# Rescheduling the per-unit x scaling pipeline (load, magnitude, exponent, scale) and its use of the gi_ps bank in the GRU plus MoE kernel

A Trainium2 kernel in raw Bass, reviewed for correctness before it was run.

## The reference

~~~python
import numpy as np
import jax
import jax.numpy as jnp
def _softmax(x, axis=-1):
    return jax.nn.softmax(x, axis=axis)
def _gelu(x):
    return jax.nn.gelu(x, approximate=True)
def _silu(x):
    return jax.nn.silu(x)
def _sigmoid(x):
    return jax.nn.sigmoid(x)
def _layernorm(x, axis=-1, eps=1e-05):
    m = jnp.mean(x, axis=axis, keepdims=True)
    v = jnp.var(x, axis=axis, keepdims=True)
    return (x - m) / jnp.sqrt(v + eps)
def _scatter_add(tgt, idx, src, axis=0):
    return tgt.at[idx].add(src)
def _segment_sum(src, seg, n):
    return jax.ops.segment_sum(src, seg, n)
kernel_name = 'mk_adaln_ffn_d1_seqx_r4_936328'
def setup_inputs(seed: int=0):
    np.random.seed(seed)
    _w = jnp.asarray
    def _rec_inputs():
        import jax
        import jax.numpy as jnp
        _rk = jax.random.key(seed)
        x = -1.394e-06 + 0.9999 * jax.random.normal(jax.random.fold_in(_rk, 1), (16, 256, 512), jnp.float32)
        _lenS = 256 - jax.random.randint(jax.random.fold_in(_rk, 7), (16,), 0, max(1, 256 // 4) + 1, jnp.int32)
        _lenS2 = 256 - jax.random.randint(jax.random.fold_in(_rk, 8), (16,), 0, max(1, 256 // 4) + 1, jnp.int32)
        cond_2048 = -0.00499425 + 1.0058 * jax.random.normal(jax.random.fold_in(_rk, 11), (16, 512), jnp.float32)
        return (x, cond_2048)
    x, cond_2048 = _rec_inputs()
    def _L0_cond_setup():
        import jax, jax.numpy as jnp
        import numpy as np
        B, T, D = (16, 128, 512)
        key = jax.random.key(seed)
        k0, k1, k2, k3 = jax.random.split(key, 4)
        scale = 1.0 / np.sqrt(D)
        return {'initial_state': jax.random.normal(k0, (B, D), jnp.float32), 'inputs': jax.random.normal(k1, (B, T, D), jnp.float32), 'W_ih': jax.random.normal(k2, (D, 3 * D), jnp.float32) * scale, 'W_hh': jax.random.normal(k3, (D, 3 * D), jnp.float32) * scale, 'b_ih': jnp.zeros((3 * D,), jnp.float32), 'b_hh': jnp.zeros((3 * D,), jnp.float32)}
    _L0_cond_all = _L0_cond_setup()
    _L0_cond_in = {k: v for k, v in _L0_cond_all.items() if k in ('W_ih', 'W_hh', 'b_ih', 'b_hh')}
    del _L0_cond_all
    def _L0_ffn_setup():
        import jax, jax.numpy as jnp
        import numpy as np
        TOP_K = 2
        key = jax.random.key(seed)
        ks = jax.random.split(key, 5)
        B, T, D, E, H = (4, 512, 512, 8, 352)
        s = 1.0 / np.sqrt(D)
        sh = 1.0 / np.sqrt(H)
        return {'x': jax.random.normal(ks[0], (B, T, D), dtype=jnp.float32), 'Wg': jax.random.normal(ks[1], (E, D), dtype=jnp.float32) * s, 'W1': jax.random.normal(ks[2], (E, H, D), dtype=jnp.float32) * s, 'W2': jax.random.normal(ks[3], (E, H, D), dtype=jnp.float32) * s, 'W3': jax.random.normal(ks[4], (E, D, H), dtype=jnp.float32) * sh}
    _L0_ffn_all = _L0_ffn_setup()
    _L0_ffn_in = {k: v for k, v in _L0_ffn_all.items() if k in ('Wg', 'W1', 'W2', 'W3')}
    del _L0_ffn_all
    return {'x': x, 'cond_2048': cond_2048, 'L0_cond_W_ih': _L0_cond_in['W_ih'], 'L0_cond_W_hh': _L0_cond_in['W_hh'], 'L0_cond_b_ih': _L0_cond_in['b_ih'], 'L0_cond_b_hh': _L0_cond_in['b_hh'], 'L0_ffn_Wg': _L0_ffn_in['Wg'], 'L0_ffn_W1': _L0_ffn_in['W1'], 'L0_ffn_W2': _L0_ffn_in['W2'], 'L0_ffn_W3': _L0_ffn_in['W3']}
def reference(x, cond_2048, L0_cond_W_ih, L0_cond_W_hh, L0_cond_b_ih, L0_cond_b_hh, L0_ffn_Wg, L0_ffn_W1, L0_ffn_W2, L0_ffn_W3):
    import jax
    import jax.numpy as jnp
    def _L0_cond_ref(initial_state, inputs, W_ih, W_hh, b_ih, b_hh):
        import jax, jax.numpy as jnp
        import numpy as np
        B, T, D = (16, 128, 512)
        def cell(h, x):
            gi = x @ W_ih + b_ih
            gh = h @ W_hh + b_hh
            i_r, i_z, i_n = jnp.split(gi, 3, axis=-1)
            h_r, h_z, h_n = jnp.split(gh, 3, axis=-1)
            r = jax.nn.sigmoid(i_r + h_r)
            z = jax.nn.sigmoid(i_z + h_z)
            n = jnp.tanh(i_n + r * h_n)
            h_new = (1.0 - z) * n + z * h
            return (h_new, h_new)
        xs = jnp.swapaxes(inputs, 0, 1)
        _, hs = jax.lax.scan(cell, initial_state, xs)
        return jnp.swapaxes(hs, 0, 1)
    def _L0_ffn_ref(x, Wg, W1, W2, W3):
        import jax, jax.numpy as jnp
        import numpy as np
        TOP_K = 2
        E = Wg.shape[0]
        scores = jnp.einsum('btd,ed->bte', x, Wg)
        topk_s, topk_i = jax.lax.top_k(scores, TOP_K)
        probs = jax.nn.softmax(topk_s, axis=-1)
        onehot = (topk_i[..., None] == jnp.arange(E)).astype(x.dtype)
        w = jnp.einsum('btk,btke->bte', probs, onehot)
        y = jnp.zeros_like(x)
        for e in range(E):
            h = jax.nn.silu(jnp.einsum('btd,hd->bth', x, W1[e])) * jnp.einsum('btd,hd->bth', x, W2[e])
            y = y + w[..., e:e + 1] * jnp.einsum('bth,dh->btd', h, W3[e])
        return y
    x = x + _L0_ffn_ref(_L0_cond_ref(cond_2048, x, L0_cond_W_ih, L0_cond_W_hh, L0_cond_b_ih, L0_cond_b_hh), L0_ffn_Wg, L0_ffn_W1, L0_ffn_W2, L0_ffn_W3)
    return x
_drawn_inputs = setup_inputs
def setup_inputs(seed=0):
    import zlib
    import numpy as np
    out = dict(_drawn_inputs(seed))
    spreads = {'L0_cond_b_ih': (0.0, 0.1), 'L0_cond_b_hh': (0.0, 0.323)}
    factors = {'cond_2048': 3.616}
    for name, (base, spread) in spreads.items():
        noise = np.random.default_rng([zlib.crc32(name.encode()), seed]).standard_normal(out[name].shape)
        drawn = base * np.exp(spread * noise) if base else spread * noise
        out[name] = jnp.asarray(drawn.astype(out[name].dtype))
    for name, factor in factors.items():
        out[name] = (out[name] * factor).astype(out[name].dtype)
    return out
~~~

## The kernel before

This version passed the check below.

Parts that the change does not touch are left out, as marked.

~~~python
import itertools
from contextlib import ExitStack
import concourse.bass as bass
from concourse import mybir
F32 = mybir.dt.float32
F32R = mybir.dt.float32r
F16 = mybir.dt.float16
I32 = mybir.dt.int32
U32 = mybir.dt.uint32
ALU = mybir.AluOpType
ACT = mybir.ActivationFunctionType
AX_X = mybir.AxisListType.X
RMAX = bass.bass_isa.ReduceOp.max
P = 128
def gru_moe_kernel(nc, x_feat, x_tok, h0_feat, w_hh, b_feat, w_gate, w_units, w_inproj, out):
    CHUNKS, _, K, CHUNK_TOK = x_feat.shape
    B = h0_feat.shape[2]
    D = K * P
    M = 3 * K
    E = w_gate.shape[2]
    UNITS = w_units.shape[0]
    HE = UNITS * P // E
    WI = w_inproj.shape[0]
    MW = M // WI
    NTOK = CHUNKS * CHUNK_TOK
    T = NTOK // B
    BS = 4
    BTOK = BS * B
    UNITS_X = NTOK // P
    GS = P // B
    GROUPS = NTOK // P
    CAP = NTOK
    SLOTS = CAP // P
    DUMMY = E * SLOTS
    TILES = (2 * NTOK + E * (P - 1)) // P
    FULL = -((E * (P - 1) - 2 * NTOK) // P)
    NOBODY = 1 << 20
    HB = 3
    PARTS = ((0, 0), (0, 1), (1, 0))
    assert GS == 8 and E == 8 and HE == 352 and TILES == 71 and FULL == 57
    FIRST = 52
    CYCLE = 4
    MAIN_TILES = (T - FIRST) // CYCLE
    MAG_AT = ((-1, -1, 0), (1, 2, 6), (7, 8, 12), (13, 14, 18), (19, 20, 24), (25, 26, 30), (31, 32, 32),
              (41, 40, 39))
    HIGH_AT = tuple((6 * e + 3, 6 * e + 4, 6 * e + 5) for e in range(6)) + ((36, 37, 38), (44, 46, 48))
    ORDER = ((0, 1, 2),) * 6 + ((0, 2, 1), (1, 0, 2))
    LOW_AT = tuple(tuple((6 * e + 4 + 2 * i, 6 * e + 5 + 2 * i) for i in range(3)) for e in range(5))
    LOW_AT += (((34, 34), (35, 35), (36, 36)), ((37, 37), (38, 38), (39, 39)), ((45, 45), (47, 47), (49, 49)))
    RAW_SLOT = (7, 5, 6, 7, 5, 6, 7, 7)
    RAW_AFTER = {3: 0, 4: 1, 5: 2, 6: 3}
    LAST_RAW_AT = (39, 38, 20)
    def lows(e, w):
        return 6 * e + 2 * (ORDER[e].index(w) + 1)
    OUT_AT = tuple(range(4, 50, 3))
    def base(j):
        return FIRST + CYCLE * j
    def stage(j):
        return (j + 7) // 2 if j < FULL else GROUPS
    BLOCKS = T // BS
    EARLY = 12
    HALF, GATE = M // 2, M // 3
    BATCHES = [(0, 0, HALF, 0, 0), (0, HALF, M, 1, 0)]
    for i in range(1, BLOCKS):
        if i > EARLY:
            BATCHES += [(i, 0, HALF, 0, 2), (i, HALF, M, 1, 3)]
        elif i % 2:
            BATCHES += [(i, 0, GATE, 1, 0), (i, GATE, 2 * GATE, 1, 1), (i, 2 * GATE, M, 0, 2)]
        else:
            BATCHES += [(i, s * M // BS, (s + 1) * M // BS, 1 - s % 2, s) for s in range(BS)]
    MADE = [sum(b[0] <= i for b in BATCHES) for i in range(BLOCKS)]
    def batches_upto(i, m):
        return 1 + min(n for n, b in enumerate(BATCHES) if b[0] == i and b[2] >= m)
    def bank_taken(n, bank):
        return max([k + 1 for k in range(n) if BATCHES[k][3] == bank], default=0)
    def batch_at(t):
        i, s = divmod(t, BS)
        return [("G", n) for n, b in enumerate(BATCHES) if b[0] == i + 1 and b[4] == s]
    def x_low_at(t):
        return t % GS == (3 if t < BS * EARLY else 5)
    def blocks(t):
        work = [("P1", e) for e in range(E) if t == max(MAG_AT[e]) + 1]
        work += [("P2", e) for e in range(E) if t == max(MAG_AT[e]) + 2]
        if t // GS + 1 < UNITS_X and t % GS < 2:
            work += [("X1" if t % GS == 0 else "X2", t // GS + 1)]
        work += batch_at(t)
        j, s = divmod(t - FIRST, CYCLE)
        if j >= 0:
            before = [], [("D0", j - 1)], [("D1", j - 1)], []
            work += ([("A", j)], [("B", j)], [], [])[s] + (before[s] if j else [])
        if t >= FIRST - 3 and s == 1:
            work += [("E", j + 1)]
        g, s = divmod(t - GS, GS)
        ranked = 4 if t < BS * EARLY else 3
        if t == T - 1:
            work += [("A", MAIN_TILES)]
        soon = g == LAST - 1
        if g >= 0 and s in (2 - soon, ranked - soon):
            work += [("R1" if s == 2 - soon else "R2", g)]
        return work
    LAST = GROUPS - 1
    main = [b for t in range(T) for b in blocks(t)]
    tail = [("R1", LAST)]
    for j in range(MAIN_TILES, TILES):
        if j > MAIN_TILES:
            tail += [("A", j)]
        if j + 1 < TILES:
            tail += [("E", j + 1)]
# ... lines 109 to 117 left out
    ROUTED_BEFORE_A, BATCH_BEFORE_B, B_BEFORE_BATCH = {}, {}, {}
    routed, odd_batch, tile_b, tile_a = 0, 1, 0, 0
    A_BEFORE_R = {}
# ... lines 121 to 134 left out
    GRU = "R HN R_HN N_PRE Z N_H Z_NH H_HI H_NEW H_LO".split()
    FFN = "GATE HID MAG EXP UP_SCALE DOWN_SCALE HID_LO".split()
    ROUTE = "SCORE TOP INDEX INDEX_F HOT_0 HOT_1 PAIRS GAP RANK COUNT PICK POS POS_I BASE".split()
# ... lines 138 to 141 left out
    def route(g, name):
        return len(ROUTE) * g + ROUTE.index(name) + 1
    def behind_n(t):
        return 3 * t + 2
    UP1, UP2, UP3 = 0, 2 * K * HE, 4 * K * HE
    WCOLS = UP3 + 2 * HB * D
    SLOT = WCOLS // 2
    RAW2, RAW3 = K * HE, 2 * K * HE
    with ExitStack() as ctx:
        def sb(name, shape, dt=F32):
            return ctx.enter_context(nc.sbuf_tensor(name, shape, dt))
        def ps(name, shape, dt=F32):
            return ctx.enter_context(nc.psum_tensor(name, shape, dt))
        def sem(name):
            return ctx.enter_context(nc.semaphore(name))
# ... lines 157 to 186 left out
        xs = sb("xs", [P, 2, K, P], F16)
        gi = sb("gi", [P, 2, M, BTOK])
        xgt = sb("xgt", [P, 4 * D], F16)
        spare = wexp[:].rearrange("p e n -> p (e n)").bitcast(F32)
# ... lines 191 to 195 left out
        WORK = 4 * D
        work = sb("work", [P, WORK // 4 + 2 * HE + HB * P])
        cols = [0]
        def part(n):
            cols[0] += n
            return work[:, cols[0] - n:cols[0]]
        ysc_0 = part(D)
        sig = part(HE)
# ... lines 204 to 218 left out
        def x_slot(j):
            return 0 if j < MAIN_TILES else 1 + (j - MAIN_TILES) % 3
        def g_slot(j):
            return 0 if j < MAIN_TILES else 1 + (j - MAIN_TILES) % 4
        def t_slot(j):
            return 0 if j < MAIN_TILES else 1 + (j - MAIN_TILES) % 2
        def h_slot(j):
            return 0 if j < MAIN_TILES else (j - MAIN_TILES) % 2
        def y_slot(j):
            return 0 if j < MAIN_TILES else (j + 1 - MAIN_TILES) % 3
        asum = sb("asum", [P, 2])
        hexp = sb("hexp", [P, 1])
# ... lines 231 to 247 left out
        RING = 8
# ... lines 249 to 281 left out
        h_tok = nc.dram_tensor("h_tok", [NTOK, 2 * D], F16, kind="Internal").ap()
        meta = nc.dram_tensor("meta", [(DUMMY + 1) * P, 2], F32, kind="Internal").ap()
# ... lines 284 to 288 left out
        b_ps = ps("b_ps", [P, 512])
        gi_ps = ps("gi_ps", [P, 512])
        y_ps = ps("y_ps", [P, 512])
        turned_ps = ps("turned_ps", [P, 1024], F16)
        BATCH_BANKS = (gi_ps, b_ps)
        GI_BATCHES = len(BATCHES)
        def route_ps(g):
            return a_ps if g < LAST else gi_ps
        small_loaded = sem("small_loaded")
        whh_loaded = [sem(f"whh_loaded_{k}") for k in range(K)]
# ... lines 299 to 325 left out
        x_spread = sem("x_spread")
        x_scaled = sem("x_scaled")
        x_hi = sem("x_hi")
        x_lo = sem("x_lo")
# ... lines 330 to 338 left out
        gi_mm = sem("gi_mm")
        gi_taken = sem("gi_taken")
        gates_open = sem("gates_open")
        r_seeded = sem("r_seeded")
        n_seeded = sem("n_seeded")
        z_seeded = sem("z_seeded")
        gh_ready = sem("gh_ready")
        gru_ops = sem("gru_ops")
        sig_r = sem("sig_r")
# ... lines 348 to 375 left out
        SC_W, SC_H, SC_G, SC_PW, SC_PH, SC_PG, SC_IH, SC_INV, SC_GAP = range(9)
        SC_SEED, SC_MINUS = 10, 11
        def scale(i):
            return sc[:, i:i + 1]
        def inverse(j, i):
            return tsc[:, j % RING, i:i + 1]
        def h_parts(t):
            g, s = divmod(t, GS)
            return hlog[:, g % 2, :, :, s * B:(s + 1) * B]
        def raw_in(e, w):
            if e == E - 1:
                return (place(7, RAW3, RAW3 + RAW2), place(7, 0, RAW2), work[:, 0:HB * D])[w]
            return place(RAW_SLOT[e], *((0, RAW2), (RAW2, RAW3), (RAW3, SLOT))[w])
        def split_out(e, w, i):
            at, size = ((UP1, UP2 // 2), (UP2, UP2 // 2), (UP3, HB * D))[w]
            return wexp[:, e, at + i * size:at + (i + 1) * size]
        def weights(e, w, i):
            at, size = ((UP1, UP2 // 2), (UP2, UP2 // 2), (UP3, HB * D))[w]
            return wexp[:, bass.ds(e, 1), at + i * size:at + (i + 1) * size]
        def wi_raw(p):
            n = MW * K * P
            return spare[:, 2 * SLOT + p * n:2 * SLOT + (p + 1) * n]
        RAW_DMAS = [[16 * n for n in (u, u, HB)] for u in
                    (((e + 1) * HE - 1) // P - e * HE // P + 1 for e in range(E))]
        TURNED = y_ps[0:3, 0:P]
        SPREAD = y_ps[:, P:P + 3]
        X_TURNED = gi_ps[0:1, HALF * BTOK:HALF * BTOK + P]
        X_SPREAD = gi_ps[:, 0:1]
        ACT_HIGHS = 2
        N_CONSTS, N_SETUP = 15, 59
        block = ctx.enter_context(nc.Block())
        @block.sync
        def _(sp):
            def load_x(u):
                c, at = divmod(u * P, CHUNK_TOK)
                if u:
                    sp.wait_ge(x_lo, u)
                sp.dma_start(x_raw[:], x_feat[c][:, :, at:at + P]).then_inc(x_loaded, 16)
            def load_units(e, w):
                got = raw_loaded[e][w]
                if w < 2:
                    up = raw_in(e, w).rearrange("p (k h) -> p k h", k=K)
                    r = e * HE
                    while r < (e + 1) * HE:
                        u, r0 = divmod(r, P)
                        n = min(P - r0, (e + 1) * HE - r)
                        sp.dma_start(up[:, :, r - e * HE:r - e * HE + n],
                                     w_units[u][:, w * K * P:(w + 1) * K * P].rearrange("p (c h) -> p c h", h=P)
                                     [:, :, r0:r0 + n]).then_inc(got, 16)
                        r += n
                    return
# ... lines 427 to 477 left out
            def turn_rows(g):
                sp.wait_ge(gru_ops, gru(GS * g + GS - 1, "H_LO"))
                if g:
                    sp.wait_ge(h_stored, 16 * g)
                sp.wait_ge(x_mag, min(g + 3, UNITS_X))
                sp.dma_start_transpose(xrow[:].rearrange("p (c f) -> p c f", f=P),
                                       hlog[:, g % 2].rearrange("p k i t -> p (k i t)")).then_inc(rows_turned, 16)
            def store_rows(g):
                sp.wait_ge(rows_turned, 16 * (g + 1))
                sp.dma_start(h_tok[g * P:(g + 1) * P], xrow[:]).then_inc(h_stored, 16)
            load_x(0)
            sp.dma_start(h_now[:, 1], h0_feat).then_inc(small_loaded, 16)
            sp.dma_start(bias[:], b_feat).then_inc(small_loaded, 16)
            sp.dma_start(wg_raw[:], w_gate).then_inc(small_loaded, 16)
            for k in range(K):
                sp.dma_start(whh_raw[:, k], w_hh[:, k]).then_inc(whh_loaded[k], 16)
            for p in range(WI):
                sp.dma_start(wi_raw(p), w_inproj[p]).then_inc(wi_loaded[p], 16)
            sp.wait_ge(wi_loaded[WI - 1], 16)
            load_x(1)
            sp.wait_ge(consts, 2)
            for e in range(3):
                for w in range(3):
                    load_units(e, w)
            sp.wait_ge(filled, 1)
            sp.dma_start(meta.rearrange("(p n) c -> p (n c)", p=P), filler[:]).then_inc(meta_filled, 16)
            for t in range(T):
                if t % GS == (4 if t < BS * EARLY else 6) and t // GS + 2 < UNITS_X:
                    load_x(t // GS + 2)
                load_raw(t)
                if t in OUT_AT:
                    n = NTOK // len(OUT_AT)
                    i = OUT_AT.index(t)
                    dst, src = (v[i * n:(i + 1) * n].rearrange("(a b) d -> b a d", b=GS) for v in (out, x_tok))
                    sp.dma_start(dst, src).then_inc(out_ready, 16)
                if t % GS == 1 and t >= GS:
                    turn_rows(t // GS - 1)
                if t % GS == 3 and t >= GS:
                    store_rows(t // GS - 1)
                for j in range(MAIN_TILES):
                    if t == base(j) - CYCLE:
                        sp.wait_ge(gh_ready, behind_n(t))
                        take_up(j)
                    elif t == base(j) - 2:
                        turn_gathered(j)
                    elif t == base(j) + 3 and j < MAIN_TILES - 1:
                        turn_hidden(j)
                if t == T - 6:
                    take_up(MAIN_TILES)
                    take_up(MAIN_TILES + 1)
                elif t == T - 3:
                    turn_gathered(MAIN_TILES)
                elif t == T - 2:
# ... lines 531 to 545 left out
        def _(pool):
            G = nc.gpsimd
# ... lines 548 to 552 left out
            def gather(j):
# ... lines 554 to 560 left out
                elif j:
                    pool.wait_ge(gathered_turned[(j - 1) % 4], 16 * ((j - 1) // 4 + 1))
                else:
                    pool.wait_ge(prep_mag, 3 * E)
                pool.indirect_dma_start(
# ... lines 566 to 568 left out
            def add_rows(j):
                pool.wait_ge(y_taken, j + 1)
                if j:
                    pool.wait_ge(y_added, 16 * j)
                else:
                    pool.wait_ge(out_ready, 16 * len(OUT_AT))
                pool.indirect_dma_start(
# ... lines 576 to 587 left out
            def grow(g):
                grown = scan[:, 0, E + 1:2 * E + 1]
                if g < GROUPS:
# ... lines 591 to 594 left out
                    chain(G.tensor_tensor(fill[:], fill[:], done[:], ALU.add))
                else:
                    chain(G.tensor_scalar(grown, fill[:], 0.0, None, ALU.is_gt))
                for i in range(3):
# ... lines 599 to 633 left out
            for t in range(T):
                for j in reversed(range(TILES)):
                    if t == (base(j) - 3 if j < MAIN_TILES else T - 4 + 2 * (j - MAIN_TILES)):
                        pool.wait_ge(gh_ready, behind_n(t))
                        gather(j)
                    elif t == base(j) + 8:
                        pool.wait_ge(gh_ready, behind_n(t))
                        add_rows(j)
                g, s = divmod(t - GS, GS)
                if g >= 0 and s == 5 - (g == LAST - 1):
                    pool.wait_ge(gh_ready, behind_n(t))
                    append(g, 0)
                    if g == LAST - 1:
                        append(g, 1)
                    grow(g)
                elif 1 <= g and s == 1:
                    pool.wait_ge(gh_ready, behind_n(t))
                    append(g - 1, 1)
            gather(MAIN_TILES + 2)
# ... lines 653 to 668 left out
        def _(act):
            S = nc.scalar
            def x_magnitude(u):
                act.wait_ge(x_loaded, 16 * (u + 1))
                if u:
# ... lines 674 to 678 left out
            def x_high(u):
                act.wait_ge(x_scaled, u + 1)
                act.wait_ge(gi_mm, MADE[2 * u - 1])
                S.activation(xs[:, 0], x_raw[:], ACT.Copy, scale=x_sc[:]).then_inc(x_hi, 1)
            def wi_magnitude(p):
                act.wait_ge(wi_loaded[p], 16)
                if p:
                    act.wait_ge(wi_mag, p)
                else:
                    act.wait_ge(whh_mag, K)
                S.activation(prep_junk, wi_raw(p), ACT.Abs, accum_out=wi_sum[:, p:p + 1]).then_inc(wi_mag, 1)
# ... lines 690 to 693 left out
            def measure(e, w):
# ... lines 695 to 697 left out
                if n_mag[0]:
                    act.wait_ge(prep_mag, n_mag[0])
                else:
                    act.wait_ge(wi_mag, WI)
                raw = raw_in(e, w)
# ... lines 703 to 730 left out
            def gi_of(t, gate):
                i, at = t // BS, t % BS * B
                if t % BS == 0:
                    act.wait_ge(gi_taken, batches_upto(i, (gate + 1) * GATE))
                return gi[:, i % 2, gate * K:(gate + 1) * K, at:at + B]
            def z_comes_late(t):
                return t % BS == 0 and t // BS > EARLY
            def gru_acts(t):
                act.wait_ge(gru_ops, gru(t, "R"))
# ... lines 740 to 748 left out
                S.activation(zs[:], zpre[:], ACT.Sigmoid, scale=scale(SC_MINUS)).then_inc(sig_z, 1)
                if t + 1 < T and not z_comes_late(t + 1):
                    seed(gz_ps, gi_of(t + 1, 1), z_seeded)
            def gate_sigmoid(j):
# ... lines 753 to 773 left out
            def take_hidden(j):
# ... lines 775 to 777 left out
                elif j >= MAIN_TILES:
                    act.wait_ge(pads_made, 1)
                else:
                    act.wait_ge(d_mm, j)
                S.copy(hidTs[t_slot(j)].rearrange("p c t -> p (c t)"), turned_ps[:, 0:2 * HB * P]
                       ).then_inc(tail_taken, 1)
            def take_y(j):
                act.wait_ge(d_mm, j + 1)
                last = j - 1 if j < MAIN_TILES else j - 3
                if last >= 0 and j not in (MAIN_TILES, MAIN_TILES + 1):
                    act.wait_ge(y_added, 16 * (last + 1))
                S.activation(ysc[y_slot(j)], y_ps[:], ACT.Copy, scale=yscale[:, j % 2:j % 2 + 1]
# ... lines 790 to 796 left out
            S.activation(opening[:], iota_e[:, 0:1], ACT.Sigmoid)
            x_magnitude(0)
            for k in range(K):
                act.wait_ge(whh_loaded[k], 16)
# ... lines 801 to 812 left out
            measure(0, 0)
            wi_high(WI - 1)
            x_magnitude(1)
            measure(0, 1)
            act.wait_ge(setup, N_SETUP)
            act.wait_ge(gates_open, 1)
            seed(gr_ps, gi_of(0, 0), r_seeded)
            seed(gn_ps, bhn[:], n_seeded)
            seed(gz_ps, gi_of(0, 1), z_seeded)
            for t in range(T):
                gru_acts(t)
                j, s = divmod(t - FIRST, CYCLE)
                if j >= 0:
                    if s == 0:
                        gate_sigmoid(j)
                    elif s == 1:
                        magnitude(j)
                    elif s == 2:
                        hidden_hi(j)
                        if j:
                            take_y(j - 1)
                if t >= GS and t % GS == (4 if t < BS * EARLY else 3) - (t // GS == LAST):
                    probabilities(t // GS - 1)
                if t % GS == 6 and t // GS + 2 < UNITS_X:
                    x_magnitude(t // GS + 2)
                if t % GS == (2 if t < BS * EARLY else 4) and t // GS + 1 < UNITS_X:
                    x_high(t // GS + 1)
                prep(t)
                if t + 1 < T and z_comes_late(t + 1):
                    seed(gz_ps, gi_of(t + 1, 1), z_seeded)
            for j in range(MAIN_TILES, TILES):
                gate_sigmoid(j)
                if j == MAIN_TILES:
                    probabilities(LAST)
                    take_hidden(j - 1)
                magnitude(j)
                if j > MAIN_TILES:
                    take_hidden(j - 1)
                hidden_hi(j)
                if j > MAIN_TILES:
                    take_y(j - 2)
            take_y(TILES - 2)
            take_hidden(TILES - 1)
            take_y(TILES - 1)
        @block.vector
        def _(dve):
            V = nc.vector
            n_setup = [0]
            def chain(ins):
# ... lines 862 to 884 left out
            def x_scale(u):
                dve.wait_ge(x_spread, u + 1)
                scales(x_pw[:], x_sc[:], X_SPREAD)
                if u:
                    chain(V.tensor_scalar(gi_inv[:, u % 2:u % 2 + 1], wi_pw[:], 2.0 ** -28, x_pw[:],
                                          ALU.mult, ALU.mult))
                dve.sem_inc(x_scaled, 1)
            def x_low(u):
                dve.wait_ge(x_hi, u + 1)
# ... lines 894 to 909 left out
            def take_batch(n):
                i, first, last, bank, _ = BATCHES[n]
                dve.wait_ge(gi_mm, n + 1)
                V.scalar_tensor_tensor(
                    out=gi[:, i % 2, first:last],
                    in0=BATCH_BANKS[bank][:, 0:(last - first) * BTOK].rearrange("p (m t) -> p m t", t=BTOK),
                    scalar=gi_inv[:, i // 2 % 2:i // 2 % 2 + 1],
                    in1=gi_bias[:, first:last].unsqueeze(2).to_broadcast([P, last - first, BTOK]),
                    op0=ALU.mult, op1=ALU.add).then_inc(gi_taken, 1)
            def low_halves(t):
                for e in range(E):
# ... lines 921 to 931 left out
            def gru_step(t):
                now, new = t % 2, (t + 1) % 2
                i, at = t // BS, t % BS * B
                gi_n = gi[:, i % 2, 2 * K:M, at:at + B]
                parts = h_parts(t)
# ... lines 937 to 940 left out
                def halves(dst, gh):
                    op(V.tensor_reduce(dst, gh[:].rearrange("p k a b -> p k b a"), AX_X, ALU.add))
                dve.wait_ge(gh_ready, 3 * t + 1)
                halves(rpre[:], gr_ps)
                behind_r(t)
                dve.wait_ge(gh_ready, 3 * t + 2)
                halves(hn[:], gn_ps)
                dve.wait_ge(sig_r, t + 1)
                after("HN")
                op(V.tensor_tensor(rh[:], rs[:], hn[:], ALU.mult))
                after("R_HN")
                if t % BS == 0:
                    dve.wait_ge(gi_taken, batches_upto(i, M))
                op(V.scalar_tensor_tensor(out=npre[:], in0=rh[:], scalar=scale(SC_INV), in1=gi_n,
                                          op0=ALU.mult, op1=ALU.add))
                dve.wait_ge(gh_ready, 3 * t + 3)
                halves(zpre[:], gz_ps)
                behind_z(t)
# ... lines 959 to 979 left out
                if e >= 2:
                    dve.wait_ge(prep_hi, 3 * (e - 1))
                    dve.wait_ge(prep_lo, 6 * (e - 1))
                scales(prep_pw[:], prep_sc[:, e % 2], SPREAD)
                dve.sem_inc(prep_scale, 1)
            def expert_table(e):
                V.tensor_scalar(etab[:, e, 0:2], prep_pw[:, 0:2], 2.0 ** -14, scale(SC_IH),
                                ALU.mult, ALU.mult).then_inc(etab_made, 1)
                V.tensor_scalar(etab[:, e, 2:4], prep_pw[:, 2:3].to_broadcast([P, 2]), 2.0 ** -28, None,
                                ALU.mult).then_inc(etab_made, 1)
            def behind_r(t):
                for n in batch_at(t - 1):
                    if t <= BS * EARLY:
                        take_batch(n[1])
                for e in range(E):
                    s = t - max(MAG_AT[e])
                    if s == 1:
                        expert_measure(e)
                    elif s == 2:
                        expert_largest(e)
                    elif s == 3:
                        expert_scale(e)
                if t // GS + 1 < UNITS_X:
                    if t % GS == 0:
                        x_measure(t // GS + 1)
                    elif t % GS == 1:
                        x_largest(t // GS + 1)
                    elif t % GS == 2:
                        x_scale(t // GS + 1)
                g, s = divmod(t - GS, GS)
                if g >= 0 and t < BS * EARLY:
                    if s == 3:
                        rank_scores(g)
                    elif s == 4:
                        mark(g)
                    elif s == 5:
                        take_ranks(g)
            def behind_z(t):
                for e in range(E):
                    if t == max(MAG_AT[e]) + 3:
                        expert_table(e)
                g, s = divmod(t - GS, GS)
                if g >= 0 and t < BS * EARLY:
                    if s == 3:
                        number(g)
                    elif s == 4:
                        pair(g)
            def route_op(g, name, ins, wait=True):
                ins.then_inc(route_ops, 1)
                if wait:
                    dve.wait_ge(route_ops, route(g, name))
# ... lines 1031 to 1165 left out
            for t in range(T):
                gru_step(t)
                if t >= BS * EARLY:
                    for n in batch_at(t):
                        take_batch(n[1])
                j, s = divmod(t - FIRST, CYCLE)
                if j >= 0:
                    if s == 0:
# ... lines 1174 to 1176 left out
                    elif s == 2:
                        hidden_scale(j)
                    else:
                        hidden_lo(j)
                g, s = divmod(t - GS, GS)
                if g >= 0 and t < BS * EARLY:
                    if s == 5:
                        positions(g)
# ... lines 1185 to 1192 left out
                low_halves(t)
                if t // GS + 1 < UNITS_X and x_low_at(t):
                    x_low(t // GS + 1)
            choose(LAST)
# ... lines 1197 to 1207 left out
        def _(pe):
            def recur(t):
                h = h_parts(t - 1 if t else 2 * GS - 1)
                if t:
                    pe.wait_ge(gru_ops, gru(t - 1, "H_HI"))
# ... lines 1213 to 1219 left out
                for j in range(K):
                    for k in range(K):
                        mm = pe.matmul(gr_ps[:, j], whh[:, 0, k, j * P:(j + 1) * P], h[:, k],
                                       start=False, stop=True, skip_group_check=True)
                mm.then_inc(gh_ready, 1)
                for dst, first, seeded in ((gn_ps, 2 * K, n_seeded), (gz_ps, K, z_seeded)):
                    pe.wait_ge(seeded, t + 1)
                    for j in range(K):
                        m = first + j
                        for k in range(K):
                            for i in range(2):
                                mm = pe.matmul(dst[:, j], whh[:, i, k, m * P:(m + 1) * P], h[:, k],
                                               start=False, stop=True, skip_group_check=True)
                    mm.then_inc(gh_ready, 1)
            def project(n):
                i, first, last, bank, _ = BATCHES[n]
                pe.wait_ge(x_lo, i // 2 + 1)
                if bank_taken(n, bank):
                    pe.wait_ge(gi_taken, bank_taken(n, bank))
                if n > 1 and bank and B_BEFORE_BATCH[n]:
                    pe.wait_ge(ffn_ops, ffn(B_BEFORE_BATCH[n] - 1, "HID"))
                if n == 0:
                    pe.wait_ge(x_scaled, 1)
                elif n > 1 and not bank and (i + 1) // 2 < UNITS_X:
                    pe.wait_ge(x_scaled, (i + 1) // 2 + 1)
                at = i % 2 * BTOK
                for m in range(first, last):
                    p, b = divmod(m, MW)
                    if n < 2 and b == 0:
                        pe.wait_ge(wi_lo, p + 1)
                    for c, (x_part, w_part) in enumerate(PARTS):
                        for k in range(K):
                            mm = pe.matmul(BATCH_BANKS[bank][:, (m - first) * BTOK:(m - first + 1) * BTOK],
                                           wih[:, p, w_part, (b * K + k) * P:(b * K + k + 1) * P],
                                           xs[:, x_part, k, at:at + BTOK],
                                           start=(c == 0 and k == 0), stop=(c == 2 and k == K - 1))
                mm.then_inc(gi_mm, 1)
            experts = {}
            def expert_of(j):
                g = stage(j)
                pe.wait_ge(list_ready, g + 1)
                v = pe.value_load(tile_list[j:j + 1, g:g + 1], min_val=0, max_val=DUMMY)
                experts[j] = (v >> 5) & 7
            def up(j, w):
                if w == 0:
                    pe.wait_ge(gathered_turned[j % 4], 16 * (j // 4 + 1))
                    if j:
                        pe.wait_ge(ffn_ops, ffn(j - 1, "GATE"))
                    else:
                        pe.wait_ge(prep_lo, 6 * E)
                    if ROUTED_BEFORE_A[j]:
                        pe.wait_ge(route_ops, route(ROUTED_BEFORE_A[j] - 1, "COUNT"))
                else:
                    if j:
                        pe.wait_ge(ffn_ops, ffn(j - 1, "HID"))
                    pe.wait_ge(gi_taken, BATCH_BEFORE_B[j] + 1)
                dst = (a_ps, b_ps)[w][:, 0:HE]
                for i, (a, b) in enumerate(PARTS):
# ... lines 1278 to 1282 left out
            DOWN = [(i, b) for i in range(3) for b in range(HB)]
            def down(j, todo):
                if todo[0] == DOWN[0]:
                    if j < MAIN_TILES - 1:
                        pe.wait_ge(hid_turned[j % 2], 16 * (j // 2 + 1))
                    else:
                        pe.wait_ge(tail_taken, j - MAIN_TILES + 2)
                    if j:
# ... lines 1291 to 1307 left out
            def scores(g):
# ... lines 1309 to 1312 left out
                if g == LAST:
                    pe.wait_ge(gru_ops, gru(T - 1, "H_LO"))
                    pe.wait_ge(gi_taken, len(BATCHES))
                h = hlog[:, g % 2]
                for i in range(2):
                    for k in range(K):
                        mm = pe.matmul(route_ps(g)[:, 0:2 * E], h[:, k, i],
                                       wg[:, k].rearrange("p e h -> p (e h)"),
                                       start=(i == 0 and k == 0), stop=(i == 1 and k == K - 1))
                mm.then_inc(score_mm, 1)
            def ranks(g):
                pe.wait_ge(route_ops, route(g, "PAIRS"))
                pe.matmul(route_ps(g)[:, 0:E], earlier[:], pairs[:], start=True, stop=True)
                pe.matmul(route_ps(g)[:, E:2 * E], ones[:], pairs[:], start=True, stop=True
                          ).then_inc(rank_mm, 1)
            def turn_exponents(e):
                pe.wait_ge(prep_measured, e + 2)
                if e > 0:
                    pe.wait_ge(prep_scale, e)
                pe.matmul(TURNED, prep_exp[:], ident[:], start=True, stop=True).then_inc(prep_turned, 1)
            def spread_exponents(e):
                pe.wait_ge(prep_topped, e + 2)
                pe.matmul(SPREAD, ones[0:3, :], prep_diag[0:3, :], start=True, stop=True).then_inc(prep_spread, 1)
            def turn_x_exponent(u):
                pe.wait_ge(x_measured, u + 1)
                if u:
                    pe.wait_ge(gi_taken, bank_taken(MADE[2 * u - 2], 0))
                pe.matmul(X_TURNED, x_exp[:], ident[:], start=True, stop=True).then_inc(x_turned, 1)
            def spread_x_exponent(u):
                pe.wait_ge(x_topped, u + 1)
                pe.matmul(X_SPREAD, ones[0:1, :], x_diag[0:1, :], start=True, stop=True).then_inc(x_spread, 1)
            def run(work):
                kind, n = work[0], work[1]
                if kind == "P1":
                    turn_exponents(n)
                elif kind == "P2":
                    spread_exponents(n)
                elif kind == "X1":
                    turn_x_exponent(n)
                elif kind == "X2":
                    spread_x_exponent(n)
                elif kind == "E":
                    expert_of(n)
                elif kind == "A":
                    up(n, 0)
                elif kind == "B":
                    up(n, 1)
                elif kind == "D0":
                    down(n, DOWN[0:5])
                elif kind == "D1":
# ... lines 1363 to 1367 left out
                elif kind == "R2":
                    ranks(n)
                else:
                    project(n)
            pe.wait_ge(setup, N_CONSTS)
# ... lines 1373 to 1394 left out
            for t in range(T):
                recur(t)
                for work in blocks(t):
                    run(work)
            for work in tail:
                run(work)
def kernel(x, cond_2048, L0_cond_W_ih, L0_cond_W_hh, L0_cond_b_ih, L0_cond_b_hh,
           L0_ffn_Wg, L0_ffn_W1, L0_ffn_W2, L0_ffn_W3):
# ... lines 1403 to 1407 left out
    B, T, D = x.shape
    K, M = D // P, 3 * D // P
    E, H, _ = np.asarray(L0_ffn_W1).shape
    STEPS, WI = 32, 4
    CHUNKS, TOK = T // STEPS, STEPS * B
# ... lines 1413 to 1437 left out
    args = [nc.dram_tensor(f"in_{n}", a.shape, mb.dt.from_np(a.dtype), kind="ExternalInput").ap()
            for n, a in arrays.items()]
    y = nc.dram_tensor("out_y", (T * B, D), mb.dt.float32, kind="ExternalOutput").ap()
# ... lines 1441 to 1444 left out
~~~

## The change

Once the FFN tiles run beside the recurrence, the scale of the next x unit is computed two steps later in each group of eight: `x_step` shifts the exponent turn, the spread and the three vector stages, and the load and magnitude of that unit move into the same group. The spread exponent moves to column 384 of `gi_ps`, out of the columns that the input-projection batches write. A bank-0 batch then no longer has to wait for the next unit's scale, so that wait leaves `project`. The exponent turn waits for the previous unit's scale instead of for the bank-0 batches.

~~~diff
--- before.py
+++ after.py
@@ -75,15 +75,17 @@
         return max([k + 1 for k in range(n) if BATCHES[k][3] == bank], default=0)
     def batch_at(t):
         i, s = divmod(t, BS)
         return [("G", n) for n, b in enumerate(BATCHES) if b[0] == i + 1 and b[4] == s]
+    def x_step(t):
+        return t % GS - (0 if t < FIRST + CYCLE else 2)
     def x_low_at(t):
         return t % GS == (3 if t < BS * EARLY else 5)
     def blocks(t):
         work = [("P1", e) for e in range(E) if t == max(MAG_AT[e]) + 1]
         work += [("P2", e) for e in range(E) if t == max(MAG_AT[e]) + 2]
-        if t // GS + 1 < UNITS_X and t % GS < 2:
-            work += [("X1" if t % GS == 0 else "X2", t // GS + 1)]
+        if t // GS + 1 < UNITS_X and x_step(t) in (0, 1):
+            work += [("X1" if x_step(t) == 0 else "X2", t // GS + 1)]
         work += batch_at(t)
         j, s = divmod(t - FIRST, CYCLE)
         if j >= 0:
             before = [], [("D0", j - 1)], [("D1", j - 1)], []
@@ -399,9 +401,9 @@
                     (((e + 1) * HE - 1) // P - e * HE // P + 1 for e in range(E))]
         TURNED = y_ps[0:3, 0:P]
         SPREAD = y_ps[:, P:P + 3]
         X_TURNED = gi_ps[0:1, HALF * BTOK:HALF * BTOK + P]
-        X_SPREAD = gi_ps[:, 0:1]
+        X_SPREAD = gi_ps[:, HALF * BTOK:HALF * BTOK + 1]
         ACT_HIGHS = 2
         N_CONSTS, N_SETUP = 15, 59
         block = ctx.enter_context(nc.Block())
         @block.sync
@@ -501,10 +503,13 @@
                     load_units(e, w)
             sp.wait_ge(filled, 1)
             sp.dma_start(meta.rearrange("(p n) c -> p (n c)", p=P), filler[:]).then_inc(meta_filled, 16)
             for t in range(T):
-                if t % GS == (4 if t < BS * EARLY else 6) and t // GS + 2 < UNITS_X:
+                if t % GS == 4 and t < BS * EARLY:
                     load_x(t // GS + 2)
+                elif t % GS == 0 and t >= FIRST + CYCLE and t // GS + 1 < UNITS_X:
+                    sp.wait_ge(gh_ready, behind_n(t))
+                    load_x(t // GS + 1)
                 load_raw(t)
                 if t in OUT_AT:
                     n = NTOK // len(OUT_AT)
                     i = OUT_AT.index(t)
@@ -832,10 +837,12 @@
                         if j:
                             take_y(j - 1)
                 if t >= GS and t % GS == (4 if t < BS * EARLY else 3) - (t // GS == LAST):
                     probabilities(t // GS - 1)
-                if t % GS == 6 and t // GS + 2 < UNITS_X:
+                if t % GS == 6 and t < BS * EARLY:
                     x_magnitude(t // GS + 2)
+                elif t % GS == 1 and t >= FIRST + CYCLE and t // GS + 1 < UNITS_X:
+                    x_magnitude(t // GS + 1)
                 if t % GS == (2 if t < BS * EARLY else 4) and t // GS + 1 < UNITS_X:
                     x_high(t // GS + 1)
                 prep(t)
                 if t + 1 < T and z_comes_late(t + 1):
@@ -999,13 +1006,13 @@
                         expert_largest(e)
                     elif s == 3:
                         expert_scale(e)
                 if t // GS + 1 < UNITS_X:
-                    if t % GS == 0:
+                    if x_step(t) == 0:
                         x_measure(t // GS + 1)
-                    elif t % GS == 1:
+                    elif x_step(t) == 1:
                         x_largest(t // GS + 1)
-                    elif t % GS == 2:
+                    elif x_step(t) == 2:
                         x_scale(t // GS + 1)
                 g, s = divmod(t - GS, GS)
                 if g >= 0 and t < BS * EARLY:
                     if s == 3:
@@ -1239,10 +1246,8 @@
                 if n > 1 and bank and B_BEFORE_BATCH[n]:
                     pe.wait_ge(ffn_ops, ffn(B_BEFORE_BATCH[n] - 1, "HID"))
                 if n == 0:
                     pe.wait_ge(x_scaled, 1)
-                elif n > 1 and not bank and (i + 1) // 2 < UNITS_X:
-                    pe.wait_ge(x_scaled, (i + 1) // 2 + 1)
                 at = i % 2 * BTOK
                 for m in range(first, last):
                     p, b = divmod(m, MW)
                     if n < 2 and b == 0:
@@ -1335,9 +1340,9 @@
                 pe.matmul(SPREAD, ones[0:3, :], prep_diag[0:3, :], start=True, stop=True).then_inc(prep_spread, 1)
             def turn_x_exponent(u):
                 pe.wait_ge(x_measured, u + 1)
                 if u:
-                    pe.wait_ge(gi_taken, bank_taken(MADE[2 * u - 2], 0))
+                    pe.wait_ge(x_scaled, u)
                 pe.matmul(X_TURNED, x_exp[:], ident[:], start=True, stop=True).then_inc(x_turned, 1)
             def spread_x_exponent(u):
                 pe.wait_ge(x_topped, u + 1)
                 pe.matmul(X_SPREAD, ones[0:1, :], x_diag[0:1, :], start=True, stop=True).then_inc(x_spread, 1)
~~~

## The check

The check is the build for the chip, then a run in the instruction-level simulator with its race detector on. The run must end, and the outputs must be finite and agree with the reference within bounds. The ways it can end:

A. it passes
B. a data race: two accesses to the same memory (SBUF, PSUM or DRAM) that nothing orders, a PSUM bank conflict among them
C. a semaphore race: a wait that different increments can meet, or an increment or clear that is not ordered with a wait and can change what the wait sees
D. deadlock or hang: instructions wait on each other for ever, whether the build finds the cycle, the simulator stops, or the run times out
E. NaN or inf turns up in an output or on the way
F. wrong values: finite, but they differ from the reference by more than the check allows
G. a read of memory that was never written or still holds another tile's data, or an access out of bounds
H. the build refuses the kernel: no space, an operand or instruction that the hardware rules do not allow, or a check of the builder such as low-precision accumulation
I. the chip stops the program with an error

## The review, before the run

Sizes: T=256, GS=8, BS=4, EARLY=12, FIRST+CYCLE=56, UNITS_X=32, HALF*BTOK=384.

**Coverage of units.** Safe.
- Loads: 0 and 1 in setup, 2..7 at t=4..44, 8..31 at t=56..240.
- Magnitudes: 0 and 1 in setup, 2..7 at t=6..46, 8..31 at t=57..241.
- `x_measure`: 1..7 at t=0..48, 8..31 at t=58..242. `x_step` is negative at t%8 of 0 and 1 from t=56, so nothing runs twice.
- Unit 8, in order: load 56, magnitude 57, X1 58, X2 59, scale and high 60, low 61, first batch 62.

**Deadlock.** `turn_rows(6)` at t=57 waits for `x_mag` 9. `x_magnitude(8)` meets it at t=57, and its load is earlier on SP at t=56. The same holds each later group, and `min(g + 3, UNITS_X)` covers the end. Keeping the old `x_scaled` wait in `project` would have hung at t=58, because that scale now comes at t=60; removing it closes that.

**SBUF reuse.** Safe.
- `x_raw`: `load_x` still waits for `x_lo`.
- - `xs`: `x_high` waits for `gi_mm` at `MADE[2u-1]`, whose batches, from t=56, run at t%8 of 2 and 3.
- - `gi_inv` alternates by unit, and `x_scale` has `chain` waits on `setup` before and after the write to it.

**Written bits.** Every group in `gi_ps` opens with start and closes before the next one. X1 followed by a batch clears bits, not data, so `X_TURNED` survives until it is read.

**gi_ps from t=56.** Ordered.
- X1 and then the bank-0 batch run at t%8=2. `take_batch` runs at the end of that vector step, then `x_largest` at 3.
- X2 waits for `x_topped`.
- `x_scale` runs at 4. The next bank-0 batch is at 6, behind `recur`, which waits for `H_HI` of step 5.

**X1 without the `gi_taken` wait.** It still waits for `x_measured`. The vector engine issues that increment after `take_batch` of the earlier bank-0 batch, and `gru_ops` already relies on in-order vector completion. Probably safe.

**gi_ps before t=56: least trust.** Here `x_step` has no shift, so `x_scale(u)` runs in `behind_r(t)` at t = 2, 10, 18, 26, 34, 42 and 50. It reads `X_SPREAD`, column 384 of `gi_ps`. In the same steps `batch_at(t)` yields a bank-0 batch: `(i, 2 * GATE, M, 0, 2)` for odd blocks up to 11, and `(13, 0, HALF, 0, 2)` at t=50. The tensor engine writes columns 0..255 or 0..383 of that bank.

Waits in front of that project at t=10 (u=2, block 3):
- `x_lo` ≥ 2 covers the previous unit.
- `gi_taken` covers block 2's last bank-0 batch, taken in `behind_r(8)`.
- `recur(10)` waits for `H_HI` of step 9.
- The n and z seeds for step 10 come from ACT's step 9.

None follows `x_scale(2)`, which the vector engine runs after `gh_ready` 31. The opposite order is missing too: `x_scale` waits only for `x_spread`, signalled before this batch. At t=2, 26, 34 and 42 an expert exponent matmul adds a wait on vector work, but `behind_r` issues that work before `x_scale`.

The removed line, `pe.wait_ge(x_scaled, (i + 1) // 2 + 1)`, was the only edge.

The columns are disjoint, so no value changes. The Trainium skill's PSUM page says two engines on one bank and quadrant collide even at different columns, and it requires guarding by bank. The older code appears to do so: `turn_exponents` waits for `prep_scale` though `TURNED` and `SPREAD` do not overlap. In time the 64 n and z matmuls probably put the batch after the read, but that is no order. A byte-granular detector would let this pass.

**Numerics and build.** Values are unchanged. `X_SPREAD` is a one-column slice inside the bank.

Chances: A 0.37, B 0.55, C 0.02, D 0.03, E 0.005, F 0.01, G 0.005, H 0.005, I 0.005.

Forecast: B.

## The result

The version failed with a data race.

~~~text
PsumBankConflict: PSUM bank conflict (core 0): PE WRITE(gi_ps) and the earlier DVE READ(gi_ps) both use PSUM bank 5, partitions 0-31, and nothing orders them: the earlier instruction is DVE instruction #108 and engine PE is only synchronized with DVE instructions through #106. Two engines may not access one 2048-byte PSUM bank within the same 32-partition quadrant at the same time, reads included and whether or not their bytes overlap (here partitions 0-127 on DVE and 0-127 on PE): the bank is one single-ported RAM per partition and the hardware does not arbitrate. On trn2 the NEFF runs to completion and NRT reports TRAINIUM_NC_ERROR_TYPE_PSUM_COLLISION (NRT_EXEC_COMPLETED_WITH_ERR, code 1004), a colliding read can return corrupted data and a colliding Activation or DVE write is mostly dropped; measured for every pairing of a PE write, an Activation read or write and a DVE read or write in one block, clean across quadrants and across banks. Order the two with a semaphore wait, or put them on different banks. (neuron-cc's scheduler fences such pairs, in a pass concourse does not run; Tile serializes the accesses to each PSUM bank.)
Prior Instruction I-9927 : DVE TensorScalarPtr wait:S[setup]>=64 out=[dt.int32@x_sc_set:[[1, 128], [1, 1]]] in=[dt.float32@gi_ps_set+384:[[512, 128], [1, 1]], -8388608, 2248146944] op0=AluOpType.mult reverse0=False op1=AluOpType.add reverse1=False apply_transpose=False is_tensor_scalar_addr=False is_scalar_tensor_tensor=False is_tensor_tensor_scan=False negate_second_output=False  update:S[setup]++1
Current Instruction I-19309 :  PE Matmult wait:S[gi_taken]>=1 out=[dt.float32@gi_ps_set:[[512, 128], [1, 64]]] in=[dt.float16@xs_set+64:[[1024, 128], [1, 64]], dt.float16@wih_set+7168:[[12288, 128], [1, 128]]] start_tensor_calc=True stop_tensor_calc=False tile_size=(128, 128) tile_position=(0, 0) 
~~~

## The repair

A later version passed the same check. Against the failing version:

~~~diff
--- before.py
+++ after.py
@@ -396,19 +396,19 @@
             return wexp[:, bass.ds(e, 1), at + i * size:at + (i + 1) * size]
         def wi_raw(p):
             n = MW * K * P
             return spare[:, 2 * SLOT + p * n:2 * SLOT + (p + 1) * n]
         RAW_DMAS = [[16 * n for n in (u, u, HB)] for u in
                     (((e + 1) * HE - 1) // P - e * HE // P + 1 for e in range(E))]
         TURNED = y_ps[0:3, 0:P]
         SPREAD = y_ps[:, P:P + 3]
         X_TURNED = gi_ps[0:1, HALF * BTOK:HALF * BTOK + P]
-        X_SPREAD = gi_ps[:, HALF * BTOK:HALF * BTOK + 1]
+        X_SPREAD = gi_ps[:, 0:1]
         ACT_HIGHS = 2
         N_CONSTS, N_SETUP = 15, 59
         block = ctx.enter_context(nc.Block())
         @block.sync
         def _(sp):
             def load_x(u):
                 c, at = divmod(u * P, CHUNK_TOK)
                 if u:
                     sp.wait_ge(x_lo, u)
@@ -1241,18 +1241,21 @@
             def project(n):
                 i, first, last, bank, _ = BATCHES[n]
                 pe.wait_ge(x_lo, i // 2 + 1)
                 if bank_taken(n, bank):
                     pe.wait_ge(gi_taken, bank_taken(n, bank))
                 if n > 1 and bank and B_BEFORE_BATCH[n]:
                     pe.wait_ge(ffn_ops, ffn(B_BEFORE_BATCH[n] - 1, "HID"))
                 if n == 0:
                     pe.wait_ge(x_scaled, 1)
+                elif n > 1 and not bank and (i + 1) // 2 < UNITS_X:
+                    early = BS * (i - 1) < FIRST + CYCLE
+                    pe.wait_ge(x_scaled, ((i + 1) // 2 if early else i // 2) + 1)
                 at = i % 2 * BTOK
                 for m in range(first, last):
                     p, b = divmod(m, MW)
                     if n < 2 and b == 0:
                         pe.wait_ge(wi_lo, p + 1)
                     for c, (x_part, w_part) in enumerate(PARTS):
                         for k in range(K):
                             mm = pe.matmul(BATCH_BANKS[bank][:, (m - first) * BTOK:(m - first + 1) * BTOK],
                                            wih[:, p, w_part, (b * K + k) * P:(b * K + k + 1) * P],
@@ -1335,19 +1338,19 @@
                 if e > 0:
                     pe.wait_ge(prep_scale, e)
                 pe.matmul(TURNED, prep_exp[:], ident[:], start=True, stop=True).then_inc(prep_turned, 1)
             def spread_exponents(e):
                 pe.wait_ge(prep_topped, e + 2)
                 pe.matmul(SPREAD, ones[0:3, :], prep_diag[0:3, :], start=True, stop=True).then_inc(prep_spread, 1)
             def turn_x_exponent(u):
                 pe.wait_ge(x_measured, u + 1)
                 if u:
-                    pe.wait_ge(x_scaled, u)
+                    pe.wait_ge(gi_taken, bank_taken(MADE[2 * u - 2], 0))
                 pe.matmul(X_TURNED, x_exp[:], ident[:], start=True, stop=True).then_inc(x_turned, 1)
             def spread_x_exponent(u):
                 pe.wait_ge(x_topped, u + 1)
                 pe.matmul(X_SPREAD, ones[0:1, :], x_diag[0:1, :], start=True, stop=True).then_inc(x_spread, 1)
             def run(work):
                 kind, n = work[0], work[1]
                 if kind == "P1":
                     turn_exponents(n)
                 elif kind == "P2":
~~~

## Which parts matter

Each of these was run through the same check:

- only the part of the repair at lines 405 to 405 (from `X_SPREAD = gi_ps[:, HALF * BTOK:HALF * BTOK + 1]`) of the failing version: failed with a data race, as before
- only the part of the repair at lines 1250 to 1250 (from `at = i % 2 * BTOK`) of the failing version: passed the check
- only the part of the repair at lines 1344 to 1344 (from `pe.wait_ge(x_scaled, u)`) of the failing version: failed with a data race, as before

## Why

**The two instructions.** The tool names a vector read of `gi_ps_set+384` that writes `x_sc_set`, and a tensor-engine write of 64 columns of `gi_ps_set`. The read is in `scales(x_pw[:], x_sc[:], X_SPREAD)` inside `x_scale`, since column 384 is `HALF * BTOK`.

The write can be counted out.
- It carries `S[gi_taken]>=1`, so `bank_taken(n, bank)` is 1 and the last bank-0 batch before it is batch 0.
- `BATCHES` begins with two entries for block 0, and block 1 then gives n = 2, 3 and 4. Only n=4, `(i, 2 * GATE, M, 0, 2)`, is on bank 0.
- Its first m is 8, so p, b = 2, 2. The weight offset is 2·2·1536 + 8·128 = 7168, and the `xs` offset is 64 because block 1 is odd. Both match the message.
- `batch_at` places n=4 at t=2.

The read is `x_scale(1)`, which `behind_r(2)` issues. `x_scale(0)` is ruled out, because `project(0)` waits for `x_scaled` 1 and the tensor engine runs in order.

**The missing edge.** At t=2 the tensor engine runs `recur(2)`, then `spread_exponents(0)`, then `project(4)`.
- `recur(2)` waits for `H_HI` of step 1.
- `spread_exponents(0)` waits for `prep_topped` 2. By the order of `behind_r`, `expert_largest(0)` comes before `x_scale(1)`.
- `project(4)` waits for `x_lo` and for `gi_taken` 1, both older.

None of these follows the read. This fits "only synchronized with DVE instructions through #106" against #108, although the lines that would map those numbers are left out.

In the other direction, `x_scale(1)` waits for `x_spread` 2. That is signalled by X2 at t=1, before the batch.

The earlier version had the edge. `pe.wait_ge(x_scaled, (i + 1) // 2 + 1)` gives `x_scaled` ≥ 2 for i=1, which is exactly the end of `x_scale(1)`. The change deleted that line and moved `X_SPREAD` to column 384.

The move makes the bytes disjoint, since batch 4 writes columns 0 to 255. It stays in the same 2 KiB bank and on the same partitions, and the conflict rule goes by bank and quadrant. Before t=56 `x_step` has no shift, so the scale still falls in the same step as the batch. By the same reading t = 10, 18, 26, 34, 42 and 50 have the same pair; the tool reported only the first.

**The repair.** The runs of parts decide. The hunk that puts an `x_scaled` wait back into `project` passes alone, with `X_SPREAD` still at column 384 and `turn_x_exponent` still waiting for `x_scaled`. Moving the column back alone fails with a data race, and so does restoring the `gi_taken` wait in `turn_x_exponent`. Neither cures this failure, and the pass needs neither.

The restored wait cures the fault: the matmul cannot start until the increment that the vector code places after the read.

For blocks with `BS * (i - 1) < FIRST + CYCLE` it is the old formula. For later blocks it asks only for `i // 2 + 1`. The old formula there would want `x_scaled` 9 at t=58, while `x_scale(8)` comes at t=60 behind `gh_ready` that the tensor engine has yet to raise. By reading, that would hang (not run). Also by reading, the later blocks are already ordered through `recur`, so the weaker wait there adds no needed edge (not run).

**Not settled.** The bodies of `scales`, `chain` and `expert_largest` are left out. They would show what #107 is and how `dve.sem_inc(x_scaled, 1)` is held behind the last read.

## On a chip

It could do harm on a chip: the tool message and the Trainium skill's page "PSUM — Partial Sum Buffer" both say that a tensor-engine write and a vector read of one bank and quadrant at the same time end the run with status 1004 and can corrupt the read, here the scale of an x unit. It strikes only if the two overlap in time; 64 n and z matmuls of the same step stand before the batch on the tensor engine, and nothing shown measures whether they keep it clear.

## The review in hindsight

The review was right in letter and cause. The deciding step was to list what stands before the batch in each early step and set it against the place of `x_scale` in `behind_r`: "None follows `x_scale(2)`". It then named the deleted `x_scaled` wait as "the only edge", and the run of that hunk alone bears this out. It worked t=10 in full, while the reported conflict is at t=2; its list contains t=2, with the remark that the expert matmul's wait falls too early.

One real flaw is the weight left on a pass. "A byte-granular detector would let this pass" was a doubt about the checker, although the check's own description counts a PSUM bank conflict as a data race and the skill's PSUM page goes by bank and quadrant.

Its "Probably safe" for the changed wait in `turn_x_exponent` also held: the run that kept that line passed.

## What to carry to other kernels

Moving a small PSUM operand to unused columns of the same bank does not free it from the other engine's accesses: order is needed per bank and 32-partition quadrant. When a change deletes a semaphore wait because a stage has moved, check every range of the loop in which the stage did not move, and list what else orders the two accesses there. Of another engine's own work, a wait covers at most what that engine issued before the increment, so compare the position of that increment with the access itself, and check that the increment comes after the access has completed.
